# A change to a kernel

A Trainium2 kernel in raw Bass. Each change is traced through the code before it is run; then its result is given, and at the end why.

## The inputs

From the reference program:

~~~python
kernel_name = 'mk_decoder_preln_d2_seqx_r4_d52c7d'
~~~

The reference program's inputs, by name, type and shape:

~~~text
x: float32 [2, 1024, 256]
ctx_1024: float32 [2, 64, 256]
L0_attn_Wq: float32 [256, 1024]
L0_attn_Wkv: float32 [256, 2048]
L0_attn_Wo: float32 [1024, 256]
L0_attn_bo: float32 [256]
L0_attn_rel_emb: float32 [32, 16]
L0_xattn_Wq: float32 [256, 512]
L0_xattn_Wk: float32 [256, 512]
L0_xattn_Wv: float32 [256, 512]
L0_xattn_Wo: float32 [512, 256]
L0_xattn_bo: float32 [256]
L0_ffn_norm_weight: float32 [256]
L0_ffn_gate_weight: bfloat16 [8, 256]
L0_ffn_gate_bias: bfloat16 [8]
L0_ffn_mlp1_weight: bfloat16 [8, 512, 256]
L0_ffn_mlp1_bias: bfloat16 [8, 512]
L0_ffn_mlp2_weight: bfloat16 [8, 256, 256]
L0_ffn_mlp2_bias: bfloat16 [8, 256]
L1_attn_la_wqs: float32 [16, 256, 64]
L1_attn_la_wks: float32 [16, 256, 64]
L1_attn_la_wvs: float32 [16, 256, 64]
L1_attn_la_pw: float32 [1024, 256]
L1_attn_la_pb: float32 [256]
L1_attn_la_g: float32 [256]
L1_attn_la_b: float32 [256]
L1_attn_lf_w1: float32 [256, 1024]
L1_attn_lf_b1: float32 [1024]
L1_attn_lf_w2: float32 [1024, 256]
L1_attn_lf_b2: float32 [256]
L1_attn_lf_g: float32 [256]
L1_attn_lf_b: float32 [256]
L1_attn_sa_wqs: float32 [16, 256, 64]
L1_attn_sa_wks: float32 [16, 256, 64]
L1_attn_sa_wvs: float32 [16, 256, 64]
L1_attn_sa_pw: float32 [1024, 256]
L1_attn_sa_pb: float32 [256]
L1_attn_sa_g: float32 [256]
L1_attn_sa_b: float32 [256]
L1_attn_pf_w1: float32 [256, 1024]
L1_attn_pf_b1: float32 [1024]
L1_attn_pf_w2: float32 [1024, 256]
L1_attn_pf_b2: float32 [256]
L1_attn_pf_g: float32 [256]
L1_attn_pf_b: float32 [256]
L1_xattn_W_qa: float32 [8, 256, 256]
L1_xattn_b_qa: float32 [8, 256]
L1_xattn_W_ka: float32 [8, 256, 256]
L1_xattn_b_ka: float32 [8, 256]
L1_xattn_W_va: float32 [8, 256, 256]
L1_xattn_b_va: float32 [8, 256]
L1_xattn_W_qt: float32 [8, 256, 256]
L1_xattn_b_qt: float32 [8, 256]
L1_xattn_W_kt: float32 [8, 256, 256]
L1_xattn_b_kt: float32 [8, 256]
L1_xattn_W_vt: float32 [8, 256, 256]
L1_xattn_b_vt: float32 [8, 256]
L1_xattn_W_o: float32 [8, 256, 256]
L1_xattn_b_o: float32 [8, 256]
L1_xattn_W_ffn: float32 [8, 256, 256]
L1_xattn_b_ffn: float32 [8, 256]
L1_xattn_gamma: float32 [8, 256]
L1_xattn_beta: float32 [8, 256]
L1_xattn_gating_factor: float32 [8]
L1_ffn_Wg: float32 [256, 8]
L1_ffn_A: float32 [8, 256, 16]
L1_ffn_B: float32 [8, 16, 256]
~~~

## The kernel

This version passes the check below. Parts that the changes do not touch are left out, as marked.

~~~python
import math
from contextlib import ExitStack, contextmanager
import numpy as np
import concourse.bass as bass
from concourse import mybir
F32 = mybir.dt.float32
F32R = mybir.dt.float32r
BF16 = mybir.dt.bfloat16
ALU = mybir.AluOpType
ACT = mybir.ActivationFunctionType
AX = mybir.AxisListType
P = 128
D = 256
KC = D // P
B, T = 2, 1024
N = B * T
CH = 512
NT = CH // P
NCH = N // CH
EPS = 1e-5
H0, DH = 16, 64
HP = H0 // 2
NKEY = 64
XH, WIN = 8, 4
# ... lines 25 to 27 left out
SEG = 32
FF = 1024
EH, EHD = 8, 32
# ... lines 31 to 34 left out
class Signals:
    def __init__(self, nc, ctx, phase):
        self.nc, self.ctx, self.phase, self.made = nc, ctx, phase, {}
    def __call__(self, name):
        if name not in self.made:
            self.made[name] = self.ctx.enter_context(self.nc.semaphore(f"{self.phase}_{name}"))
# ... lines 41 to 47 left out
        self.sig, self.banks, self.units = sig, banks, units
        self.at = {u: i for i, u in enumerate(units)}
# ... lines 50 to 73 left out
def norm_stats(v, sig, ln, x, st, mv, tiles):
    for t in range(tiles):
        v.bn_stats(st[:, t, :], x[:, t, :]).then_inc(sig(f"{ln}_stats"), 1)
    for t in range(tiles):
        v.wait_ge(sig(f"{ln}_stats"), t + 1)
        v.bn_aggr(mv[:, t, :], st[:, t, :]).then_inc(sig(f"{ln}_var"), 1)
def norm_rstd(g, sig, ln, mv, rs, mhalf, tiles):
    g.wait_ge(sig(f"{ln}_var"), tiles)
    g.tensor_scalar(rs[:, 0:tiles], mv[:, 0:tiles, 1], EPS, None, ALU.add).then_inc(sig(f"{ln}_eps"), 1)
    g.wait_ge(sig(f"{ln}_eps"), 1)
    g.tensor_tensor(rs[:, 0:tiles], rs[:, 0:tiles], mhalf[:, 0:tiles], ALU.pow).then_inc(sig(f"{ln}_rstd"), 1)
def norm_apply(v, sig, ln, x, out, mv, rs, tiles):
    v.wait_ge(sig(f"{ln}_rstd"), 1)
    for t in range(tiles):
        v.tensor_scalar(out[:, t, :], x[:, t, :], mv[:, t, 0:1], rs[:, t:t + 1],
                        ALU.subtract, ALU.mult).then_inc(sig(f"{ln}_h"), 1)
# ... lines 90 to 92 left out
        bank = banks.take(pe, f"{stage}", k)
# ... lines 94 to 96 left out
def columns_act(a, sig, banks, stage, cols):
    for k in range(KC):
        a.wait_ge(sig(f"{stage}_ps"), k + 1)
        a.activation(cols[:, k, :], banks(stage, k), ACT.Copy).then_inc(sig(f"{stage}_out"), 1)
def rows_pe(pe, sig, banks, stage, cols, weight, pieces, width=D):
    for u in range(NT // 2):
        bank = banks.take(pe, stage, u)
# ... lines 104 to 109 left out
def top_two(v, sig, name, chain, logits, rev, w, combine):
# ... lines 111 to 131 left out
    v.tensor_tensor(combine[:, :, :], one[:, :, :], two[:, :, :], ALU.add).then_inc(sig(f"{name}_combine"), 1)
# ... lines 133 to 140 left out
def setup(nc, A, S, K, psum):
    with ExitStack() as ctx:
        sig = Signals(nc, ctx, "s")
        def sb(name, shape, dt=F32):
            return ctx.enter_context(nc.sbuf_tensor(f"s_{name}", shape, dt))
# ... lines 146 to 153 left out
        be, wev, bev = sb("be", [P, 4, KC]), sb("wev", [P, 2, KC, D]), sb("bev", [P, D])
# ... lines 155 to 159 left out
        with nc.Block() as block:
            @block.sync
            def _(sp):
                for dst, src in ((emb[:, :], A["rel_emb"]), (hot[:, :], A["hot"])):
                    sp.dma_start(dst, src).then_inc(sig("ld_table"), 16)
                for dst, src in ((ctxT[:, :, :], A["ctxT"]), (pe_[:, :, :], A["posT"]),
                                 (wk[:, :, :], A["b_wk"]), (wv[:, :, :], A["b_wv"])):
                    sp.dma_start(dst, src).then_inc(sig("ld_b"), 16)
                for dst, src in ((we[:, :, :, :], A["e_wk"]), (be[:, :, :], A["e_bk"]), (wev[:, :, :, :], A["e_wv"]),
                                 (bev[:, :], A["e_bv"]), (cs[:, :, :], A["e_kcs"]), (gate[:, :], A["e_gate"])):
                    sp.dma_start(dst, src).then_inc(sig("ld_e"), 16)
                sp.wait_ge(sig("table_out"), 4)
                sp.dma_start(S["table"][:, :], table[:, :]).then_inc(sig("st"), 16)
                sp.wait_ge(sig("zeroed"), 3)
                for wn in range(B * WIN):
                    sp.dma_start(S["vb"][wn, :, :], zero[:, :]).then_inc(sig("st_zero"), 16)
                sp.wait_ge(sig("st_zero"), 16 * B * WIN)
                sp.wait_ge(sig("bv_out"), 1)
                for h in range(XH):
                    dst = S["vb"].rearrange("w (h k) n -> h w k n", h=XH)[h, :, :, h * DH:(h + 1) * DH]
                    sp.dma_start(dst, vrow[:, h * DH:(h + 1) * DH]).then_inc(sig("st"), 16)
                sp.wait_ge(sig("kb_out"), 2)
                sp.dma_start(S["kb"].rearrange("w p n -> p w n"),
                             kb[:, :, :, :].rearrange("p w h k -> p w (h k)")).then_inc(sig("st"), 16)
                sp.wait_ge(sig("ek_out"), 2 * 4)
                sp.dma_start(S["ek"].rearrange("b p n -> p b n"),
                             ek[:, :, :, :, :].rearrange("p b s m k -> p b (s m k)")).then_inc(sig("st"), 16)
                sp.wait_ge(sig("ev_out"), 1)
                sp.dma_start(S["ev"].rearrange("b p n -> p b n"), ev[:, :, :]).then_inc(sig("st"), 16)
                sp.wait_ge(sig("st"), 16 * (1 + XH + 3))
            @block.gpsimd
            def _(g):
                g.memset(zero[:, :], 0.0).then_inc(sig("zeroed"), 1)
                g.memset(kb[:, :, :, :], 0.0).then_inc(sig("zeroed"), 1)
                g.memset(ek[:, :, :, :, :], 0.0).then_inc(sig("zeroed"), 1)
                g.wait_ge(sig("ld_b"), 16 * 4)
                for b in range(B):
                    g.tensor_tensor(hc[:, :, b * NKEY:(b + 1) * NKEY], ctxT[:, :, b * NKEY:(b + 1) * NKEY],
                                    pe_[:, :, :], ALU.add).then_inc(sig("hc"), 1)
            @block.scalar
            def _(a):
                a.dma_start(w[:, :, :], A["a_wqkv"].rearrange("h p n -> p h n")).then_inc(sig("ld_w"), 16)
                for c in range(4):
                    a.wait_ge(sig("table_ps"), c + 1)
                    a.activation(table[:, c * 512:(c + 1) * 512], psum[0:H0, c, :], ACT.Copy).then_inc(sig("table_out"), 1)
                a.wait_ge(sig("ld_w"), 16)
                a.activation(whi[:, :, :], w[:, :, :], ACT.Copy).then_inc(sig("w_hi"), 1)
# ... lines 207 to 216 left out
                a.dma_start(S["wqkv"].rearrange("h p s n -> p s h n")[:, 0, :, :], whi[:, :, :].bitcast(F32)).then_inc(sig("st_w"), 16)
                a.dma_start(S["wqkv"].rearrange("h p s n -> p s h n")[:, 1, :, :], wlo[:, :, :].bitcast(F32)).then_inc(sig("st_w"), 16)
                a.wait_ge(sig("st_w"), 32)
            @block.tensor
            def _(pe):
# ... lines 222 to 225 left out
                pe.wait_ge(sig("hc"), B)
                for hp in range(4):
                    for k in range(KC):
                        last = pe.matmul(psum[:, 4, hp * P:(hp + 1) * P], wk[:, k, hp * P:(hp + 1) * P], hc[:, k, :],
# ... lines 230 to 244 left out
                for s in range(2):
                    for b in range(B):
# ... lines 247 to 252 left out
            def _(v):
                chain = Chain(v, sig("v_chain"))
                v.wait_ge(sig("w_hi"), 1)
                v.tensor_tensor(wlo[:, :, :], w[:, :, :], whi[:, :, :].bitcast(F32), ALU.subtract).then_inc(sig("w_lo"), 1)
# ... lines 257 to 260 left out
                chain(v.tensor_scalar(gate[:, :], gate[:, :], EHD ** -0.5, None, ALU.mult))
                for s in range(2):
                    v.wait_ge(sig("ek_ps"), s + 1)
                    for m in range(KC):
                        i = 2 * s + m
                        for sw, dst in ((0, t1), (1, t2)):
                            chain(v.scalar_tensor_tensor(dst[:, i, :], psum[:, 6 + s, (sw * KC + m) * P:(sw * KC + m + 1) * P],
                                                         be[:, 2 * s + sw, m:m + 1], cs[:, sw, :], ALU.add, ALU.mult))
                        chain(v.tensor_tensor(t1[:, i, :], t1[:, i, :], t2[:, i, :], ALU.add))
                        chain(v.tensor_scalar(t1[:, i, :], t1[:, i, :], gate[:, 0:1] if s else EHD ** -0.5, None, ALU.mult))
                    for h in range(4):
                        rows = slice(h * EHD, (h + 1) * EHD)
                        for b in range(B):
                            last = v.tensor_copy(ek[rows, b, s, :, h * NKEY:(h + 1) * NKEY],
                                                 t1[rows, 2 * s:2 * s + 2, b * NKEY:(b + 1) * NKEY])
                        last.then_inc(sig("ek_out"), 1)
                v.wait_ge(sig("ev_ps"), 1)
                v.tensor_tensor(ev[:, :, :], psum[:, 0, :].rearrange("p (b n) -> p b n", b=B),
                                over_tiles(bev[:, :], B), ALU.add).then_inc(sig("ev_out"), 1)
        sig.clear()
def self_attention(nc, A, S, K, psum):
    ident, mhalf = K["ident"], K["mhalf"]
    tiles = N // P
    with ExitStack() as ctx:
        def sb(name, shape, dt=F32):
            return ctx.enter_context(nc.sbuf_tensor(f"a_{name}", shape, dt))
        hT = [sb("hT_hi", [P, KC, N], F32R), sb("hT_lo", [P, KC, N], F32R)]
        with ExitStack() as inner:
            sig = Signals(nc, inner, "an")
            x = inner.enter_context(nc.sbuf_tensor("an_x", [P, tiles, D], F32))
            h = inner.enter_context(nc.sbuf_tensor("an_h", [P, tiles, D], F32))
            st = inner.enter_context(nc.sbuf_tensor("an_st", [P, tiles, 6], F32))
            mv = inner.enter_context(nc.sbuf_tensor("an_mv", [P, tiles, 2], F32))
            rs = inner.enter_context(nc.sbuf_tensor("an_rs", [P, tiles], F32))
            units = [(k, c) for c in range(NCH) for k in range(KC)]
            with nc.Block() as block:
                @block.sync
                def _(sp):
                    sp.dma_start(x[:, :, :], A["x_rev"].rearrange("(t p) d -> p t d", p=P)).then_inc(sig("ld"), 16)
                @block.gpsimd
                def _(g):
                    norm_rstd(g, sig, "n", mv, rs, mhalf, tiles)
                @block.tensor
                def _(pe):
                    for u, (k, c) in enumerate(units):
                        pe.wait_ge(sig("n_h"), NT * (c + 1))
                        for t in range(NT):
                            last = pe.transpose(psum[:, u, t * P:(t + 1) * P], h[:, c * NT + t, k * P:(k + 1) * P], ident[:, :])
                        last.then_inc(sig("hT_ps"), 1)
                @block.scalar
                def _(a):
                    for u, (k, c) in enumerate(units):
                        a.wait_ge(sig("hT_ps"), u + 1)
                        a.activation(hT[0][:, k, c * CH:(c + 1) * CH], psum[:, u, :], ACT.Copy).then_inc(sig("hT_hi"), 1)
                @block.vector
                def _(v):
                    v.wait_ge(sig("ld"), 16)
                    norm_stats(v, sig, "n", x, st, mv, tiles)
                    norm_apply(v, sig, "n", x, h, mv, rs, tiles)
                    for u, (k, c) in enumerate(units):
                        v.wait_ge(sig("hT_hi"), u + 1)
                        cols = slice(c * CH, (c + 1) * CH)
                        v.tensor_tensor(hT[1][:, k, cols], psum[:, u, :], hT[0][:, k, cols].bitcast(F32), ALU.subtract)
# ... lines 324 to 354 stand in the diff
                sp.dma_start(W[:, :, :, :].rearrange("p s k n -> p s (k n)").bitcast(F32),
# ... lines 356 to 377 stand in the diff
                    else:
                        for t in range(NT):
                            tile = slice(b * T + c * CH + t * P, b * T + c * CH + (t + 1) * P)
                            for i, (ws, hs, k) in enumerate(parts):
                                last = pe.matmul(bank[:, t * P:(t + 1) * P], hT[hs][:, k, tile], W[:, ws, k, 2 * P:3 * P],
# ... lines 383 to 436 stand in the diff
                            last = a.activation(Q[0:DH, hl, b, (1 - c) * CH:(2 - c) * CH],
                                                psum[hl * DH:(hl + 1) * DH, u % 8, ::-1], ACT.Copy, scale=-DH ** -0.5)
                        elif what == "k":
                            for half in range(2):
                                last = a.activation(KH[half * DH:(half + 1) * DH, hl, b, c * CH:(c + 1) * CH], rows, ACT.Copy)
# ... lines 442 to 479 stand in the diff
                            tok = slice((1 - c) * CH, (2 - c) * CH)
                            last = v.scalar_tensor_tensor(Q[DH:2 * DH, hl, b, tok], psum[hl * DH:(hl + 1) * DH, u % 8, ::-1],
                                                          -DH ** -0.5, Q[0:DH, hl, b, tok].bitcast(F32), ALU.mult, ALU.subtract)
                        elif what == "k":
                            tok = slice(c * CH, (c + 1) * CH)
# ... lines 485 to 533 stand in the diff
            queues = [pairs[i::2] for i in range(2)]
            @block.sync
            def _(sp):
                for dst, src in queues[0]:
                    sp.dma_start(dst, src).then_inc(loaded, 16)
                sp.wait_ge(loaded, 16 * len(pairs))
            @block.scalar
            def _(a):
                for dst, src in queues[1]:
                    a.dma_start(dst, src).then_inc(loaded, 16)
                a.wait_ge(loaded, 16 * len(pairs))
        nc.gpsimd.sem_clear(loaded)
        nc.all_engine_barrier()
def cross_and_mixture(nc, A, S, K, psum):
    ident, identb, mhalf, rev = K["ident"], K["identb"], K["mhalf"], K["rev"]
    with ExitStack() as ctx:
        sig = Signals(nc, ctx, "b")
        def sb(name, shape, dt=F32):
            return ctx.enter_context(nc.sbuf_tensor(f"b_{name}", shape, dt))
        wo, bwq, bwo = sb("wo", [P, HP, D]), sb("wq", [P, KC, 512]), sb("bwo", [P, 4, D])
        w1 = sb("w1", [P, KC, E0 * 2 * I0], BF16)
        w2b, w2 = sb("w2b", [P, E0, KC, D], BF16), sb("w2", [P, E0, KC, D])
        gw, gb = sb("gw", [P, KC, E0], BF16), sb("gb", [P, E0], BF16)
        b1b, b1 = sb("b1b", [P, E0, 2, KC], BF16), sb("b1", [P, E0, 2, KC])
        b2b, b2 = sb("b2b", [E0, D], BF16), sb("b2", [E0, D])
        bo_a, bo_b, nw = sb("bo_a", [P, D]), sb("bo_b", [P, D]), sb("nw", [P, D])
        load(nc, [(wo[:, :, :], A["a_wo"]), (bwq[:, :, :], A["b_wq"]), (bwo[:, :, :], A["b_wo"]),
                  (w1[:, :, :], A["m_w1"]), (w2b[:, :, :, :], A["m_w2"]), (gw[:, :, :], A["m_gw"]),
                  (gb[:, :], A["m_gb"]), (b1b[:, :, :, :], A["m_b1"]), (b2b[:, :], A["m_b2"]),
                  (bo_a[:, :], A["a_bo"]), (bo_b[:, :], A["b_bo"]), (nw[:, :], A["m_nw"])])
        with nc.Block() as block:
            @block.vector
            def _(v):
                v.tensor_copy(w2[:, :, :, :], w2b[:, :, :, :])
                v.tensor_copy(b2[:, :], b2b[:, :])
                v.tensor_copy(b1[:, :, 0, :], b1b[:, :, 0, :])
                v.tensor_scalar(b1[:, :, 1, :], b1b[:, :, 1, :], 1.0, None, ALU.add)
        oT = sb("oT", [P, HP, CH])
        x, h, x1, x2 = (sb(n, [P, NT, D]) for n in ("x", "h", "x1", "x2"))
        hT = sb("hT", [P, KC, CH])
        st, mv, rs = sb("st", [P, NT, 6]), sb("mv", [P, NT, 2]), sb("rs", [P, NT])
# ... lines 575 to 578 left out
        pT = sb("pT", [P, CH])
# ... lines 580 to 596 left out
        with nc.Fori(0, B) as b, nc.Fori(0, 2) as half, turn(nc, sig) as block:
            c = b * 2 + half
            def rows(t):
                return t[bass.ds(c * CH, CH), :].rearrange("(t p) d -> p t d", p=P)
            @block.sync
            def _(sp):
                sp.dma_start(x[:, :, :], rows(A["x"])).then_inc(sig("ld_x"), 16)
                sp.dma_start(oT[:, :, :], S["oT"][:, :, bass.ds(c * CH, CH)].rearrange("h p n -> p h n")).then_inc(sig("ld_o"), 16)
                sp.dma_start(kb[:, :, :], S["kb"][bass.ds(c * 2, 2), :, :].rearrange("w p n -> p w n")).then_inc(sig("ld_kv"), 16)
                sp.dma_start(vb[:, :, :], S["vb"][bass.ds(c * 2, 2), :, :].rearrange("w p n -> p w n")).then_inc(sig("ld_kv"), 16)
                sp.wait_ge(sig("x3"), 1)
                sp.dma_start(rows(S["x3"]), h[:, :, :]).then_inc(sig("st"), 16)
                grid = S["x3p"].rearrange("(b i h t l) d -> b h l i t d", b=B, i=SEG, h=2, t=NT)
                for l in range(4):
                    sp.dma_start(grid[bass.ds(b, 1), bass.ds(half, 1), l, :, :, :].rearrange("b h i t d -> (b h i) t d"),
                                 h[l * SEG:(l + 1) * SEG, :, :]).then_inc(sig("st"), 16)
                sp.wait_ge(sig("st"), 16 * 5)
            @block.tensor
            def _(pe):
                pe.wait_ge(sig("ld_o"), 16)
                rows_pe(pe, sig, banks, "ay", oT, wo, HP)
                columns_pe(pe, sig, banks, "bT", h, ident, "bn_h", NT)
# ... lines 619 to 627 left out
                for t in range(NT):
                    for m in range(4):
                        cols = slice(t * P + m * 2 * WK, t * P + (m + 1) * 2 * WK)
# ... lines 631 to 635 left out
                for t in range(NT):
                    last = pe.transpose(bank[:, t * P:(t + 1) * P],
                                        pr[:, t * XH:(t + 1) * XH, :].rearrange("p g k -> p (g k)"), ident[:, :])
# ... lines 639 to 661 left out
                def up(e):
                    for n in range(4):
                        m, part = n // 2, n % 2
                        bank = banks.take(pe, "m1", 4 * e + n)
                        at = e * 2 * I0 + part * I0 + m * P
# ... lines 667 to 699 left out
            def _(a):
                columns_act(a, sig, banks, "bT", hT)
                for m in range(4):
                    a.wait_ge(sig("bq_ps"), m + 1)
                    a.activation(qT[:, m, :], banks("bq", m), ACT.Copy, scale=DH ** -0.5).then_inc(sig("bq_out"), 1)
# ... lines 705 to 707 left out
                a.activation(pT[:, :], banks("bp", 0), ACT.Copy).then_inc(sig("bp_out"), 1)
                for m in range(4):
                    a.wait_ge(sig("bv_ps"), m + 1)
                    a.activation(bo[:, m, :], banks("bv", m), ACT.Copy).then_inc(sig("bv_out"), 1)
                for k in range(KC):
                    a.wait_ge(sig("mT_ps"), k + 1)
                    a.activation(nT[:, k, :], banks("mT", k).bitcast(BF16)[:, 0:CH], ACT.Copy).then_inc(sig("mT_out"), 1)
# ... lines 715 to 723 left out
                a.activation(cT[:, :], banks("mc", 0)[0:E0, :], ACT.Copy).then_inc(sig("mc_out"), 1)
# ... lines 725 to 727 left out
            def _(g):
                g.wait_ge(sig("ld_x"), 16)
                g.tensor_tensor(x[:, :, :], x[:, :, :], over_tiles(bo_a[:, :], NT), ALU.add).then_inc(sig("x_bo"), 1)
                norm_rstd(g, sig, "bn", mv, rs, mhalf, NT)
                g.wait_ge(sig("ay_out"), 2)
                g.tensor_tensor(x[:, :, :], x1[:, :, :], over_tiles(bo_b[:, :], NT), ALU.add).then_inc(sig("x1_bo"), 1)
                g.wait_ge(sig("b_inv"), 1)
                g.tensor_tensor(pr[:, :, :], pr[:, :, :], spread(mx[:, :], WK), ALU.mult).then_inc(sig("b_probs"), 1)
                norm_rstd(g, sig, "mn", mv, rs, mhalf, NT)
                g.wait_ge(sig("m_ss"), NT)
                g.tensor_scalar(ss[:, :], ss[:, :], 1.0 / D, EPS, ALU.mult, ALU.add).then_inc(sig("m_ms"), 1)
                g.wait_ge(sig("m_ms"), 1)
                g.tensor_tensor(ss[:, :], ss[:, :], mhalf[:, 0:NT], ALU.pow).then_inc(sig("m_rms"), 1)
                for j in range(2 * E0):
# ... lines 742 to 744 left out
                    g.tensor_tensor(gs[:, j % 2, :], gate[:, j % 2, :], sg[:, j % 2, :], ALU.mult).then_inc(sig("m_gs"), 1)
                g.wait_ge(sig("m_out"), 1)
                g.tensor_tensor(h[:, :, :], x2[:, :, :], mo[:, :, :], ALU.add).then_inc(sig("x3"), 1)
            @block.vector
            def _(v):
                chain = Chain(v, sig("v_chain"))
                def add_rows(stage, base, ready, out):
                    v.wait_ge(sig(ready), 1)
                    for u in range(2):
                        v.wait_ge(sig(f"{stage}_ps"), u + 1)
                        v.tensor_tensor(out[:, 2 * u:2 * u + 2, :], banks(stage, u).rearrange("p (t d) -> p t d", t=2),
                                        base[:, 2 * u:2 * u + 2, :], ALU.add).then_inc(sig(f"{stage}_out"), 1)
# ... lines 757 to 763 left out
                v.tensor_tensor(pr[:, :, :], s, spread(mx[:, :], WK), ALU.subtract).then_inc(sig("bs_out"), 1)
                v.wait_ge(sig("b_exp"), 1)
                chain(v.tensor_reduce(mx[:, :], pr[:, :, :], AX.X, ALU.add))
                v.reciprocal(mx[:, :], mx[:, :]).then_inc(sig("b_inv"), 1)
# ... lines 768 to 770 left out
                for t in range(NT):
                    v.wait_ge(sig("mn_h"), t + 1)
                    v.scalar_tensor_tensor(junk[:, t, :], xc[:, t, :], 1.0, xc[:, t, :], ALU.mult, ALU.mult,
                                           accum_out=ss[:, t:t + 1]).then_inc(sig("m_ss"), 1)
                v.wait_ge(sig("m_rms"), 1)
                for t in range(NT):
                    v.scalar_tensor_tensor(nr[:, t, :], xc[:, t, :], ss[:, t:t + 1], nw[:, :],
                                           ALU.mult, ALU.mult).then_inc(sig("m_normed"), 1)
                v.wait_ge(sig("mg_ps"), 1)
                v.tensor_tensor(lg[:, :, :], banks("mg", 0)[:, 0:NT * E0].rearrange("p (t e) -> p t e", t=NT),
                                over_tiles(gb[:, :], NT), ALU.add).then_inc(sig("mg_out"), 1)
# ... lines 782 to 784 left out
                def clipped(j):
# ... lines 786 to 789 left out
                    v.tensor_scalar(gate[:, j % 2, :], banks("m1", 2 * j), b1[:, e, 0, m:m + 1], LIMIT,
                                    ALU.add, ALU.min).then_inc(sig("m_gate"), 1)
# ... lines 792 to 794 left out
                    v.tensor_scalar(lin[:, j % 2, :], banks("m1", 2 * j + 1), b1[:, e, 1, m:m + 1], LIMIT + 1.0,
                                    ALU.add, ALU.min).then_inc(sig("m1_out"), 2)
                def activated(j):
# ... lines 798 to 802 left out
                    v.scalar_tensor_tensor(act[:, e % 2, m, :], lin[:, j % 2, :], 1.0 - LIMIT, gs[:, j % 2, :],
                                           ALU.max, ALU.mult).then_inc(sig("m_act"), 1)
# ... lines 805 to 829 left out
def group_attention(nc, A, S, K, psum, ph, normed_first):
    ident, mhalf, eye = K["ident"], K["mhalf"], K["eye"]
    src = S["x3"] if normed_first else S["a2p"]
    with ExitStack() as ctx:
        sig = Signals(nc, ctx, ph)
        def sb(name, shape, dt=F32):
            return ctx.enter_context(nc.sbuf_tensor(f"{ph}_{name}", shape, dt))
# ... lines 837 to 850 left out
        oT = sb("oT", [P, HP, CH])
        st, mv, rs = sb("st", [P, NT, 6]), sb("mv", [P, NT, 2]), sb("rs", [P, NT])
        h1 = qT
        with nc.Block() as block:
            @block.gpsimd
            def _(g):
                g.memset(blocks[:, :, :, :], 0.0)
# ... lines 858 to 863 left out
        with nc.Fori(0, B) as b, nc.Fori(0, 2) as half, turn(nc, sig) as block:
            c = b * 2 + half
            def rows(t):
                return t[bass.ds(c * CH, CH), :].rearrange("(t p) d -> p t d", p=P)
            @block.sync
            def _(sp):
                sp.dma_start(x[:, :, :] if normed_first else e[:, :, :], rows(src)).then_inc(sig("ld_x"), 16)
                if not normed_first:
                    sp.dma_start(x[:, :, :], rows(S["x3p"])).then_inc(sig("ld_res"), 16)
                sp.wait_ge(sig("result"), 1)
                if normed_first:
                    grid = S["a2p"].rearrange("(b i h t l) d -> b h l i t d", b=B, i=SEG, h=2, t=NT)
                    for l in range(4):
                        sp.dma_start(grid[bass.ds(b, 1), bass.ds(half, 1), l, :, :, :].rearrange("b h i t d -> (b h i) t d"),
                                     z[l * SEG:(l + 1) * SEG, :, :]).then_inc(sig("st"), 16)
                    sp.wait_ge(sig("st"), 16 * 4)
                else:
                    sp.dma_start(rows(S["x4p"]), z[:, :, :]).then_inc(sig("st"), 16)
                    sp.wait_ge(sig("st"), 16)
            @block.tensor
            def _(pe):
# ... lines 885 to 902 left out
                def scores(t):
                    for par in range(2):
                        bank = banks.take(pe, "ds", 2 * t + par)
                        half_rows = slice(par * DH, (par + 1) * DH)
                        for m in range(HP):
                            for s in range(P // SEG):
                                tok = slice(t * P + s * SEG, t * P + (s + 1) * SEG)
                                last = pe.matmul(bank[s * SEG:(s + 1) * SEG, m * SEG:(m + 1) * SEG],
                                                 qT[half_rows, m, tok], kT[half_rows, m, tok], start=True, stop=True)
                        last.then_inc(sig("ds_ps"), 1)
                def values(t):
                    pe.wait_ge(sig("d_blocks"), t + 1)
                    pe.wait_ge(sig("dv_out"), 2 * (t + 1))
                    for n in range(2):
                        bank = banks.take(pe, "do", 2 * t + n)
                        for i in range(4):
                            m = 4 * n + i
                            for par in range(2):
                                last = pe.matmul(bank[par * DH:(par + 1) * DH, i * P:(i + 1) * P],
                                                 val[:, t, (2 * m + par) * DH:(2 * m + par + 1) * DH],
                                                 blocks[:, t % 2, par * HP + m, :], start=True, stop=True)
                        last.then_inc(sig("do_ps"), 1)
# ... lines 925 to 941 left out
            def _(a):
# ... lines 943 to 966 left out
            def _(g):
# ... lines 968 to 997 left out
            def _(v):
# ... lines 999 to 1016 left out
                def inverse(t):
                    v.wait_ge(sig("d_exp"), t + 1)
                    chain(v.tensor_reduce(mx[:, t % 2, :], pr[:, t % 2, :, :], AX.X, ALU.add))
                    v.reciprocal(mx[:, t % 2, :], mx[:, t % 2, :]).then_inc(sig("d_inv"), 1)
                def transposed(t):
# ... lines 1022 to 1024 left out
                    for s in range(P // SEG):
                        part = slice(s * SEG, (s + 1) * SEG)
# ... lines 1027 to 1047 left out
def context_and_low_rank(nc, A, S, K, psum, out):
    ident, mhalf, rev = K["ident"], K["mhalf"], K["rev"]
    with ExitStack() as ctx:
        sig = Signals(nc, ctx, "e")
        def sb(name, shape, dt=F32):
            return ctx.enter_context(nc.sbuf_tensor(f"e_{name}", shape, dt))
# ... lines 1054 to 1068 left out
        pT = sb("pT", [P, EH, CH])
        oT = sb("oT", [P, KC, CH])
        st, mv, rs = sb("st", [P, NT, 6]), sb("mv", [P, NT, 2]), sb("rs", [P, NT])
# ... lines 1072 to 1081 left out
        with nc.Fori(0, B) as b, nc.Fori(0, 2) as half, turn(nc, sig) as block:
            c = b * 2 + half
            @block.sync
            def _(sp):
                sp.dma_start(x[:, :, :], S["x4p"][bass.ds(c * CH, CH), :].rearrange("(t p) d -> p t d", p=P)).then_inc(sig("ld_x"), 16)
                sp.dma_start(cs[:, :, :].rearrange("p s n -> p (s n)"),
                             A["e_cs"][bass.ds(half, 1), :, :].rearrange("a p n -> (a p) n")).then_inc(sig("ld_cs"), 16)
                sp.dma_start(ek[:, :, :, :].rearrange("p s m k -> p (s m k)"),
                             S["ek"][bass.ds(b, 1), :, :].rearrange("a p n -> (a p) n")).then_inc(sig("ld_kv"), 16)
                sp.dma_start(ev[:, :], S["ev"][bass.ds(b, 1), :, :].rearrange("a p n -> (a p) n")).then_inc(sig("ld_kv"), 16)
                sp.wait_ge(sig("fo_out"), 2)
                grid = out.rearrange("b (j h t l) d -> b h l j t d", j=SEG, h=2, t=NT)
                for l in range(4):
                    sp.dma_start(grid[bass.ds(b, 1), bass.ds(half, 1), l, :, :, :].rearrange("b h j t d -> (b h j) t d"),
                                 h[l * SEG:(l + 1) * SEG, :, :]).then_inc(sig("st"), 16)
                sp.wait_ge(sig("st"), 16 * 4)
            @block.tensor
            def _(pe):
# ... lines 1100 to 1110 left out
                def scores(i):
                    t, m = i // KC, i % KC
                    bank = banks.take(pe, "es", i).rearrange("p (h k) -> p h k", h=4)
                    for s in range(2):
                        last = pe.matmul(bank[:, :, s * NKEY:(s + 1) * NKEY], qT[:, s, m, t * P:(t + 1) * P],
                                         ek[:, s, m, :].rearrange("p (h k) -> p h k", h=4), start=True, stop=True)
                    last.then_inc(sig("es_ps"), 1)
# ... lines 1118 to 1154 left out
            def _(a):
# ... lines 1156 to 1161 left out
                for i in range(NU):
                    t, m = i // KC, i % KC
                    a.wait_ge(sig("es_out"), i + 1)
                    part = pr[:, t, 4 * m:4 * m + 4, :]
# ... lines 1166 to 1179 left out
            def _(g):
                norm_rstd(g, sig, "en", mv, rs, mhalf, NT)
                g.wait_ge(sig("en_h"), NT)
                g.tensor_tensor(hb[:, :, :], h[:, :, :], over_tiles(vec[:, 0, :], NT), ALU.add).then_inc(sig("h_bo"), 1)
                for i in range(4):
                    s, m = i // 2, i % 2
                    g.wait_ge(sig("eq_out"), 2 * (i + 1))
                    g.tensor_tensor(qT[:, s, m, :], qT[:, s, m, :], turned[:, i % 2, :], ALU.add).then_inc(sig("e_q"), 1)
                for i in range(NU):
                    t, m = i // KC, i % KC
                    g.wait_ge(sig("e_inv"), i + 1)
                    part = pr[:, t, 4 * m:4 * m + 4, :]
                    g.tensor_tensor(part, part, spread(mx[:, i, :], P), ALU.mult).then_inc(sig("e_probs"), 1)
                chain = Chain(g, sig("g_chain"))
                norm_rstd(g, sig, "yn", mv, rs, mhalf, NT)
                g.wait_ge(sig("yn_h"), NT)
                chain(g.tensor_tensor(h[:, :, :], h[:, :, :], over_tiles(vec[:, 1, :], NT), ALU.mult))
                g.tensor_tensor(h[:, :, :], h[:, :, :], over_tiles(vec[:, 2, :], NT), ALU.add).then_inc(sig("e_xn"), 1)
                norm_rstd(g, sig, "fn", mv, rs, mhalf, NT)
            @block.vector
            def _(v):
# ... lines 1201 to 1205 left out
                for n in range(8):
# ... lines 1207 to 1210 left out
                    dst = turned[:, n // 2 % 2, :] if sw else qT[:, s, m, :]
# ... lines 1212 to 1219 left out
                def inverse(i):
                    t, m = i // KC, i % KC
                    v.wait_ge(sig("e_exp"), i + 1)
                    chain(v.tensor_reduce(mx[:, i, :], pr[:, t, 4 * m:4 * m + 4, :], AX.X, ALU.add))
                    v.reciprocal(mx[:, i, :], mx[:, i, :]).then_inc(sig("e_inv"), 1)
# ... lines 1225 to 1261 left out
def program(nc, A, out):
    def scratch(name, shape, dt=F32):
        return nc.dram_tensor(name, shape, dt, kind="Internal").ap()
    S = {"table": scratch("table", [H0, 2 * T]), "wqkv": scratch("wqkv", [HP, P, 2, KC * 3 * P]),
# ... lines 1266 to 1269 left out
    with ExitStack() as ctx:
        K = {name: ctx.enter_context(nc.sbuf_tensor(name, shape, dt))
             for name, shape, dt in (("ident", [P, P], F32), ("identb", [P, P], BF16), ("eye", [P, SEG], F32),
                                     ("rev", [P, E0], F32), ("mhalf", [P, N // P], F32))}
        psum = ctx.enter_context(nc.psum_tensor("psum", [P, 8, 512], F32))
        load(nc, [(K["ident"][:, :], A["ident"]), (K["eye"][:, :], A["eye"]), (K["rev"][:, :], A["rev"])])
        with nc.Block() as block:
            @block.vector
            def _(v):
                v.tensor_copy(K["identb"][:, :], K["ident"][:, :])
                v.memset(K["mhalf"][:, :], -0.5)
# ... lines 1281 to 1294 left out
def _tables():
# ... lines 1296 to 1312 left out
    return {"hot": hot, "posT": _pieces(sinus.T), "e_kcs": rotary(np.tile(np.arange(NKEY), B)), "e_cs": cs,
            "ident": np.eye(P, dtype=f32), "eye": np.tile(np.eye(SEG, dtype=f32), (P // SEG, 1)),
# ... lines 1315 to 1319 left out
def _layout(i):
# ... lines 1321 to 1326 left out
    def turned(names):
        ws, bs = [], []
# ... lines 1329 to 1377 left out
~~~

## The check

Each version is built for the chip and then run in the instruction-level simulator with its race detector on. The run must end, and the outputs must be finite and agree with the reference within bounds. A version can fail by a data race, a semaphore race, a deadlock, NaN or inf, wrong values, a read of memory that it has not written, or a refusal by the build. The simulator fills memory that was never written with NaN and refuses most reads of bytes that still belong to an earlier tile.

## Change 1, to the kernel above

~~~diff
--- before.py
+++ after.py
@@ -324,31 +324,34 @@
             sig.clear()
         sig = Signals(nc, ctx, "a")
         KT = T // P
+        GQ = 2 * P
+        GS = 2 * GQ // P
         W = sb("W", [P, 2, KC, 3 * P], F32R)
         Q = sb("Q", [P, 2, B, T], F32R)
         KH = sb("KH", [P, 2, B, T], F32R)
         KL = sb("KL", [P, 2, B, T], F32R)
-        V = sb("V", [P, B, KT, 2, 2 * DH], F32R)
+        V = sb("V", [P, B, KT, P])
         strip = sb("strip", [P, 2, STRIP])
         RING = 4
         sm = sb("sm", [P, RING, T])
-        mn, rsum = sb("mn", [P, 2 * RING]), sb("rsum", [P, 2 * RING])
-        GQ = 2 * P
-        PH, PL = sb("PH", [P, 2, KT, GQ], F32R), sb("PL", [P, 2, KT, GQ], F32R)
-        tmp = sb("tmp", [DH, 2, GQ])
+        mn, rsum = sb("mn", [P, 2 * GS]), sb("rsum", [P, 2 * GS])
+        pT = sb("pT", [P, 2, 2, KT, GQ])
+        inv = sb("inv", [P, 2, GQ])
         o = sb("o", [P, B, T])
         proj = []
         for b in range(B):
             proj += [(what, b, c) for c in range(2) for what in ("q", "k")] + [("v", b, c) for c in range(2)]
-        steps = [(hl, b, qt) for hl in range(2) for b in range(B) for qt in range(KT)]
-        NS, NG = len(steps), len(steps) // 2
-        LEAD = 4
+        steps = [(b, qt, hl) for b in range(B) for qt in range(KT) for hl in range(2)]
+        NS, NG = len(steps), len(steps) // GS
         def load_strip(eng, hp, hl):
             row = S["table"][bass.ds(hp * 2 + hl, 1), :]
             band = bass.AP(row.tensor, row.offset, [[1, P], [1, STRIP]])
             eng.dma_start(strip[:, hl, :], band).then_inc(sig(f"ld_strip{hl}"), 16)
         def scores_bank(n):
             return psum[:, 2 * (n % 2):2 * (n % 2) + 2, :].rearrange("p b n -> p (b n)")
+        def probs(n, j):
+            _, qt, hl = steps[n]
+            return pT[:, n // GS % 2, hl, 4 * j:4 * j + 4, (qt % 2) * P:(qt % 2 + 1) * P]
         with nc.Fori(0, HP) as hp, turn(nc, sig) as block:
             @block.sync
             def _(sp):
@@ -356,22 +359,22 @@
                              S["wqkv"][bass.ds(hp, 1), :, :, :].rearrange("a p s n -> p (a s) n")).then_inc(sig("ld_w"), 16)
                 load_strip(sp, hp, 0)
                 load_strip(sp, hp, 1)
-                for i, (hl, b) in enumerate((hl, b) for hl in range(2) for b in range(B)):
-                    sp.wait_ge(sig("o_out"), 4 * (i + 1))
-                    sp.dma_start(S["oT"][bass.ds(hp, 1), hl * DH:(hl + 1) * DH, b * T:(b + 1) * T].rearrange("a p n -> (a p) n"),
-                                 o[hl * DH:(hl + 1) * DH, b, :]).then_inc(sig("st"), 16)
-                sp.wait_ge(sig("st"), 16 * 4)
+                for b in range(B):
+                    sp.wait_ge(sig("o_out"), NG // B * (b + 1))
+                    sp.dma_start(S["oT"][bass.ds(hp, 1), :, b * T:(b + 1) * T].rearrange("a p n -> (a p) n"),
+                                 o[:, b, :]).then_inc(sig("st"), 16)
+                sp.wait_ge(sig("st"), 16 * B)
             @block.tensor
             def _(pe):
                 pe.wait_ge(sig("ld_w"), 16)
                 for u, (what, b, c) in enumerate(proj):
                     if u >= 8:
-                        pe.wait_ge(sig("proj_lo"), u - 7)
+                        pe.wait_ge(sig("proj_out"), u - 7)
                     bank = psum[:, u % 8, :]
                     tok = slice(b * T + c * CH, b * T + (c + 1) * CH)
+                    parts = [(ws, hs, k) for ws, hs in ((0, 0), (1, 0), (0, 1)) for k in range(KC)]
                     if what in "qk":
                         col = slice(0, P) if what == "q" else slice(P, 2 * P)
-                        parts = [(ws, hs, k) for ws, hs in ((0, 0), (1, 0), (0, 1)) for k in range(KC)]
                         for i, (ws, hs, k) in enumerate(parts):
                             last = pe.matmul(bank, W[:, ws, k, col], hT[hs][:, k, tok],
                                              start=i == 0, stop=i == len(parts) - 1)
@@ -383,54 +386,63 @@
                                                  start=i == 0, stop=i == len(parts) - 1)
                     last.then_inc(sig("proj_ps"), 1)
                 def scores(n):
-                    hl, b, qt = steps[n]
+                    b, qt, hl = steps[n]
                     if n >= 2:
                         pe.wait_ge(sig("biased"), n - 1)
                     else:
-                        pe.wait_ge(sig("proj_lo"), len(proj))
+                        pe.wait_ge(sig("proj_out"), len(proj))
                     for c in range(2):
                         for part, kk in enumerate((KH, KL)):
                             last = pe.matmul(psum[:, 2 * (n % 2) + c, :], Q[:, hl, b, qt * P:(qt + 1) * P],
                                              kk[:, hl, b, c * CH:(c + 1) * CH], start=part == 0, stop=part == 1)
                     last.then_inc(sig("scores"), 1)
                 def transposed(n):
-                    pe.wait_ge(sig("scaled"), n + 1)
-                    for j in range(2):
+                    pe.wait_ge(sig("exps"), n + 1)
+                    for j, emptied in enumerate(("pT_act", "pT_dve")):
                         if n >= 1:
-                            pe.wait_ge(sig("p_lo"), 2 * (n - 1) + j + 1)
-                        elif n == 0:
-                            pe.wait_ge(sig("proj_lo"), len(proj))
+                            pe.wait_ge(sig(emptied), n)
                         for k in range(4):
                             kt = 4 * j + k
                             last = pe.transpose(psum[:, 4 + j, k * P:(k + 1) * P], sm[:, n % RING, kt * P:(kt + 1) * P], ident[:, :])
                         last.then_inc(sig("p_ps"), 1)
-                def values(g):
-                    hl, b, _ = steps[2 * g]
-                    pe.wait_ge(sig("p_lo"), 4 * (g + 1))
-                    if g >= 2:
-                        pe.wait_ge(sig("o_out"), g - 1)
-                    for kt in range(KT):
-                        for part, pp in enumerate((PH, PL)):
-                            last = pe.matmul(psum[:, 6 + g % 2, 0:GQ], V[:, b, kt, hl, :], pp[:, g % 2, kt, :],
-                                             start=kt == 0 and part == 0, stop=kt == KT - 1 and part == 1)
-                    last.then_inc(sig("o_ps"), 1)
-                for n in range(LEAD):
-                    scores(n)
+                def values(g, part):
+                    b = steps[GS * g][0]
+                    if part == 0:
+                        pe.wait_ge(sig("pT_act"), GS * (g + 1))
+                        pe.wait_ge(sig("pT_dve"), GS * (g + 1))
+                        if g >= 2:
+                            pe.wait_ge(sig("o_out"), g - 1)
+                    per = KT // GS
+                    for kt in range(part * per, (part + 1) * per):
+                        for hl in range(2):
+                            rows = slice(hl * DH, (hl + 1) * DH)
+                            last = pe.matmul(psum[rows, 6 + g % 2, 0:GQ], V[:, b, kt, rows], pT[:, g % 2, hl, kt, :],
+                                             start=kt == 0, stop=kt == KT - 1)
+                    if part == GS - 1:
+                        pe.wait_ge(sig("inverse"), g + 1)
+                        for i in range(GS):
+                            t, hl = i // 2, i % 2
+                            at = g % 2 * GS + i
+                            last = pe.matmul(psum[hl * DH:(hl + 1) * DH, 6 + g % 2, GQ + t * P:GQ + (t + 1) * P],
+                                             rsum[:, at:at + 1].broadcast_to([P, DH]), ident[:, :], start=True, stop=True)
+                        last.then_inc(sig("o_ps"), 1)
+                scores(0)
+                scores(1)
                 for n in range(NS):
-                    if n + LEAD < NS:
-                        scores(n + LEAD)
+                    if n >= GS:
+                        values(n // GS - 1, n % GS)
                     transposed(n)
-                    if n % 2 and n >= 3:
-                        values((n - 3) // 2)
-                values(NG - 1)
+                    if n + 2 < NS:
+                        scores(n + 2)
+                for part in range(GS):
+                    values(NG - 1, part)
             @block.scalar
             def _(a):
                 for u, (what, b, c) in enumerate(proj):
                     a.wait_ge(sig("proj_ps"), u + 1)
                     bank = psum[:, u % 8, :]
                     if what == "v":
-                        last = a.activation(V[:, b, c * NT:(c + 1) * NT, :, 0:DH],
-                                            bank.rearrange("p (t h d) -> p t h d", t=NT, h=2), ACT.Copy)
+                        last = a.activation(V[:, b, c * NT:(c + 1) * NT, :], bank.rearrange("p (t n) -> p t n", t=NT), ACT.Copy)
                     for hl in range(2):
                         rows = psum[hl * DH:(hl + 1) * DH, u % 8, :]
                         if what == "q":
@@ -442,38 +454,31 @@
                     last.then_inc(sig("proj_hi"), 1)
                 def exps(n):
                     a.wait_ge(sig("biased"), n + 1)
+                    at = n % (2 * GS)
+                    if n >= 2 * GS:
+                        a.wait_ge(sig("o_ps"), n // GS - 1)
                     a.activation(sm[:, n % RING, :], sm[:, n % RING, :], ACT.Exp, scale=-1.0,
-                                 bias=mn[:, n % 8:n % 8 + 1], accum_out=rsum[:, n % 8:n % 8 + 1]).then_inc(sig("exps"), 1)
-                def second_half(g):
+                                 bias=mn[:, at:at + 1], accum_out=rsum[:, at:at + 1]).then_inc(sig("exps"), 1)
+                def spread_inverse(g):
                     a.wait_ge(sig("o_ps"), g + 1)
                     if g >= 2:
                         a.wait_ge(sig("o_out"), g - 1)
-                    a.activation(tmp[:, g % 2, :], psum[DH:2 * DH, 6 + g % 2, 0:GQ], ACT.Copy).then_inc(sig("o_low"), 1)
+                    a.activation(inv[:, g % 2, :], psum[:, 6 + g % 2, GQ:2 * GQ], ACT.Copy).then_inc(sig("inv_out"), 1)
                 exps(0)
-                exps(1)
                 for n in range(NS):
-                    if n + 2 < NS:
-                        exps(n + 2)
-                    g = n // 2
-                    if n % 2 == 0 and g >= 2:
-                        a.wait_ge(sig("o_ps"), g - 1)
-                    for j in range(2):
-                        a.wait_ge(sig("p_ps"), 2 * n + j + 1)
-                        a.activation(PH[:, g % 2, 4 * j:4 * j + 4, (n % 2) * P:(n % 2 + 1) * P],
-                                     psum[:, 4 + j, :].rearrange("p (k q) -> p k q", k=4), ACT.Copy).then_inc(sig("p_hi"), 1)
-                    if n % 2 == 0 and n >= 4:
-                        second_half((n - 4) // 2)
-                second_half(NG - 2)
-                second_half(NG - 1)
+                    if n + 1 < NS:
+                        exps(n + 1)
+                    g = n // GS
+                    if n % GS == 0 and g >= 2:
+                        spread_inverse(g - 2)
+                    a.wait_ge(sig("p_ps"), 2 * n + 1)
+                    a.activation(probs(n, 0), psum[:, 4, :].rearrange("p (k q) -> p k q", k=4), ACT.Copy).then_inc(sig("pT_act"), 1)
+                spread_inverse(NG - 2)
+                spread_inverse(NG - 1)
             @block.vector
             def _(v):
                 for u, (what, b, c) in enumerate(proj):
                     v.wait_ge(sig("proj_hi"), u + 1)
-                    bank = psum[:, u % 8, :]
-                    if what == "v":
-                        last = v.tensor_tensor(V[:, b, c * NT:(c + 1) * NT, :, DH:2 * DH],
-                                               bank.rearrange("p (t h d) -> p t h d", t=NT, h=2),
-                                               V[:, b, c * NT:(c + 1) * NT, :, 0:DH].bitcast(F32), ALU.subtract)
                     for hl in range(2):
                         rows = psum[hl * DH:(hl + 1) * DH, u % 8, :]
                         if what == "q":
@@ -485,49 +490,42 @@
                             for half in range(2):
                                 part = slice(half * DH, (half + 1) * DH)
                                 last = v.tensor_tensor(KL[part, hl, b, tok], rows, KH[part, hl, b, tok].bitcast(F32), ALU.subtract)
-                    last.then_inc(sig("proj_lo"), 1)
+                    if what == "v":
+                        v.sem_inc(sig("proj_out"), 1)
+                    else:
+                        last.then_inc(sig("proj_out"), 1)
                 def biased(n):
-                    hl, b, qt = steps[n]
+                    b, qt, hl = steps[n]
                     if n >= RING:
                         v.wait_ge(sig("p_ps"), 2 * (n - RING + 1))
                     v.wait_ge(sig("scores"), n + 1)
-                    if n % (2 * KT) == 0:
+                    if n < 2:
                         v.wait_ge(sig(f"ld_strip{hl}"), 16)
+                    at = n % (2 * GS)
                     v.tensor_tensor_reduce(out=sm[:, n % RING, :], in0=scores_bank(n), in1=strip[:, hl, qt * P:qt * P + T],
                                            scale=1.0, scalar=HUGE, op0=ALU.add, op1=ALU.min,
-                                           accum_out=mn[:, n % 8:n % 8 + 1]).then_inc(sig("biased"), 1)
-                def inverse(n):
-                    v.wait_ge(sig("exps"), n + 1)
-                    v.reciprocal(rsum[:, n % 8:n % 8 + 1], rsum[:, n % 8:n % 8 + 1]).then_inc(sig("inverse"), 1)
-                def add_halves(g):
-                    hl, b, qt = steps[2 * g]
-                    v.wait_ge(sig("o_low"), g + 1)
-                    v.tensor_tensor(o[hl * DH:(hl + 1) * DH, b, qt * P:qt * P + GQ], psum[0:DH, 6 + g % 2, 0:GQ],
-                                    tmp[:, g % 2, :], ALU.add).then_inc(sig("o_out"), 1)
-                for n in range(3):
-                    biased(n)
-                inverse(0)
+                                           accum_out=mn[:, at:at + 1]).then_inc(sig("biased"), 1)
+                def normed(g):
+                    b, qt, _ = steps[GS * g]
+                    v.wait_ge(sig("inv_out"), g + 1)
+                    v.tensor_tensor(o[:, b, qt * P:qt * P + GQ], psum[:, 6 + g % 2, 0:GQ], inv[:, g % 2, :],
+                                    ALU.mult).then_inc(sig("o_out"), 1)
+                biased(0)
+                biased(1)
                 for n in range(NS):
-                    if n + 3 < NS:
-                        biased(n + 3)
-                    if n + 1 < NS:
-                        inverse(n + 1)
-                    g = n // 2
-                    for j in range(2):
-                        v.wait_ge(sig("p_hi"), 2 * n + j + 1)
-                        dst = (slice(None), g % 2, slice(4 * j, 4 * j + 4), slice((n % 2) * P, (n % 2 + 1) * P))
-                        v.tensor_tensor(PL[dst], psum[:, 4 + j, :].rearrange("p (k q) -> p k q", k=4),
-                                        PH[dst].bitcast(F32), ALU.subtract).then_inc(sig("p_lo"), 1)
-                    if n % 2 == 0 and n >= 4:
-                        add_halves((n - 4) // 2)
-                add_halves(NG - 2)
-                add_halves(NG - 1)
-            @block.gpsimd
-            def _(g):
-                for n in range(NS):
-                    g.wait_ge(sig("inverse"), n + 1)
-                    g.tensor_scalar(sm[:, n % RING, :], sm[:, n % RING, :], rsum[:, n % 8:n % 8 + 1], None,
-                                    ALU.mult).then_inc(sig("scaled"), 1)
+                    if n + 2 < NS:
+                        biased(n + 2)
+                    g = n // GS
+                    if n % GS == GS - 1:
+                        v.wait_ge(sig("exps"), GS * (g + 1))
+                        part = rsum[:, g % 2 * GS:(g % 2 + 1) * GS]
+                        v.reciprocal(part, part).then_inc(sig("inverse"), 1)
+                    if n % GS == 0 and g >= 2:
+                        normed(g - 2)
+                    v.wait_ge(sig("p_ps"), 2 * n + 2)
+                    v.tensor_copy(probs(n, 1), psum[:, 5, :].rearrange("p (k q) -> p k q", k=4)).then_inc(sig("pT_dve"), 1)
+                normed(NG - 2)
+                normed(NG - 1)
 def load(nc, pairs):
     with nc.semaphore("load") as loaded:
         with nc.Block() as block:
~~~

### Trace

1. Hunks in order.
- Hunk 1: `V` becomes plain F32 `[P,B,KT,P]`; `PH`, `PL`, `tmp` give way to `pT [P,2,2,KT,GQ]` and `inv [P,2,GQ]`; `GS`=4; `steps` is reordered to (b,qt,hl); NS=32, NG=8; `probs` is added.
- Hunk 2: the `o` store uses two DMAs; `proj_lo` becomes `proj_out`; `parts` is hoisted.
- Hunk 3: `transposed` waits on `exps`, `pT_act`, `pT_dve`; `values` is split in four parts and gains broadcast matmuls into banks 6/7, columns 256..511; the PE loop and the ScalarE `V` copy change.
- Hunk 4: `exps` gains an `o_ps` wait; `spread_inverse` is new; ScalarE empties bank 4; the VectorE `V` low part is removed.
- Hunk 5: `v.sem_inc(proj_out)` for v units; `normed`, a grouped reciprocal, VectorE empties bank 5; the GpSimd block is removed.

2. Space. `pT` is 2·2·8·256·4 = 32 KiB, equal to `PH`+`PL`. `V` shrinks from 16 KiB to 8 KiB. The total falls.

3. Deadlock by hand.
- PE order: scores(0), scores(1), transposed(0), scores(2), and so on.
- transposed(0) needs `exps`≥1, from biased(0). scores(2) needs `biased`≥1.
- VectorE at n=0 runs biased(2), which needs `scores`≥3; PE issues scores(2) after transposed(0), which needs nothing more from VectorE.
- transposed(1) needs `pT_dve`≥1, given after biased(2). ScalarE does exps(1) and then the copy for n=0.
- PE n=4: values(0,0) needs `pT_*`≥4. VectorE n=3 first does biased(5), needing `scores`≥6 (PE n=3) and `p_ps`≥4, then `exps`≥4. All are available.
- PE n=7: values(0,3) needs `inverse`≥1 (VectorE n=3) and gives `o_ps`=1 before transposed(7). ScalarE n=7 runs exps(8), waiting `o_ps`≥1, before copy 7. values(0,3) does not need copy 7, so no cycle.
- PE n=12: values(2,0) needs `o_out`≥1, from normed(0) at VectorE n=8, after spread_inverse(0) at ScalarE n=8.
- Tail: normed runs for g=0..5 in the loop, plus 6 and 7, so `o_out`=8. SP waits for 4 and 8. No stall is found.

4. The `proj_out` increments. Units per b are q,k,q,k,v,v, so u=4,5,10,11 are v units. For these, VectorE does `v.wait_ge(proj_hi, u+1)` and then `v.sem_inc(proj_out, 1)`, with no datapath instruction carrying the increment. Can it overtake the increment of unit 3?
- Unit 3 is a k unit. Its increment rides on `last`, the fourth `KL` subtraction, and fires at completion.
- The Trainium skill, "PSUM — Partial Sum Buffer", states that a sequencer instruction only waits for earlier instructions to be dispatched, not completed, so such an increment can fire while they are still in flight.
- `proj_hi`≥5 comes from ScalarE's copy of unit 4, which depends only on `proj_ps`≥5. It does not depend on VectorE's unit 3.
- VectorE has no wait on `proj_out` between unit 3's `then_inc` and the two `sem_inc` lines.
- The two kinds of increment are therefore unordered. With units 0..2 complete (value 3), the `sem_inc` of unit 4 or unit 3's completion can each raise the value to 4.

5. Which wait is affected? `pe.wait_ge(proj_out, u-7)` for u=8..11 waits for 1,2,3,4.
- u=11 waits for 4 and then writes bank 11%8=3, the bank that unit 3's VectorE subtraction reads.
- The value 4 can be met by units {0,1,2,3} or by {0,1,2,4}. Lower thresholds can likewise be reached with sequencer increments while engine work is pending.
- In the second case PE overwrites bank 3 while VectorE still reads it.
- This structure exists on every trip of `hp` and comes before any attention step. The wait for 12 in scores(0) needs every increment and is sound.
- The ambiguous wait is met before the bank access that follows from it, which makes it a semaphore race first.

6. `sm` ring. biased(n) overwrites slot n%4 after `p_ps`≥2(n−3), which is transposed(n−4) complete. For n=4 that is 2. Exp to transpose is ordered by `exps`≥n+1. The removed GpSimd block took the `inverse` wait and `scaled`; nothing still waits on `scaled`.

7. `mn` and `rsum`.
- biased(8) writes `mn[0]` after `p_ps`≥10, which follows exps(4) complete and hence exps(0).
- exps(8) writes `rsum[0]` after `o_ps`≥1, the completion of the broadcast matmuls of g=0. Those waited `inverse`≥1, so the reciprocal is covered as well.
- For n=31 the wait is `o_ps`≥6, group 5, which used columns 4..7 last.
- The reciprocal at n=3 waits `exps`≥4. These close.

8. `pT` reuse.
- ScalarE writes slot 0 at n=8 after spread_inverse(0) waited `o_ps`≥1.
- VectorE writes at n=8 after normed(0) waited `inv_out`≥1, which follows `o_ps`≥1.
- All 2×8×256 columns of a slot are written over four steps before `pT_*`≥4(g+1).

9. Banks.
- Banks 4 and 5 are rewritten after `pT_act`/`pT_dve`≥n and are read by one engine each.
- In bank 6+g%2, ScalarE reads after `o_ps`, VectorE after `inv_out`, and PE rewrites after `o_out`≥g−1.
- First use of banks 4..7 follows the wait for `proj_out`≥12 in scores(0), in PE order. Matmuls complete in program order per the Trainium skill, "TensorE: Matmul & The Clock Gate".
- `inv` slot reuse waits `o_out`≥g−1.

10. Accumulation. hl=0 writes partitions 0..63 and hl=1 writes 64..127, which are different quadrants, so the two `start` flags do not clash. The broadcast matmuls have `start=True` in the same bank, but come after kt=7. They clear bits only, and the finished sums stay.

11. Values. Step i in a group has t=i//2 and hl=i%2, matching `steps`. The product gives out[m,n] = rsum[n], the inverse per query column. `o` columns start at qt·P with qt=0,2,4,6. `ld_strip{hl}` is waited at n=0 and n=1 for hl=0 and hl=1.

12. Operands. `V` and `pT` are both F32 in SBUF. The stationary operand `broadcast_to([P, DH])` has a zero step; the Trainium skill does not say whether TensorE accepts it. The printed lines do not show `sem_inc` used elsewhere. Both leave some chance of a refusal that cannot be decided here.

13. Weighing. No deadlock, unwritten read or index fault appears. The broadcast operand is an undecided build risk. The fault shown by the printed lines is in steps 4 and 5: `proj_out` mixes completion increments with sequencer increments that nothing orders, and the wait for 4 at u=11 can be met by different increments. The bank 3 conflict is a consequence and comes second. The forecast is a semaphore race on `proj_out`.

Verdict before the run: it fails with a semaphore race (chance of passing: 27 in 100).

### Result

The version failed with a semaphore race.

~~~text
SemaphoreRace: PE (I-666) waits for semaphore $138 a_proj_out >= 1, which can be met by DVE (I-1649) (incremented it to 1) and also by DVE (I-1664) (incremented it to 5): on hardware the wait may pass after either.
~~~

## Trying a fix

Steps 4 and 5 found this fault. The message shows PE's wait for `a_proj_out` >= 1, at u=8: DVE I-1649 is unit 0's increment, and I-1664, reaching 5, is unit 4's unordered `sem_inc`. The repair must take v units from this count and use ScalarE's `proj_hi` for them.

~~~diff
--- before.py
+++ after.py
@@ -391,5 +391,6 @@
                         pe.wait_ge(sig("biased"), n - 1)
                     else:
-                        pe.wait_ge(sig("proj_out"), len(proj))
+                        pe.wait_ge(sig("proj_hi"), len(proj))
+                        pe.wait_ge(sig("proj_out"), sum(what != "v" for what, _, _ in proj))
                     for c in range(2):
                         for part, kk in enumerate((KH, KL)):
@@ -491,7 +492,5 @@
                                 part = slice(half * DH, (half + 1) * DH)
                                 last = v.tensor_tensor(KL[part, hl, b, tok], rows, KH[part, hl, b, tok].bitcast(F32), ALU.subtract)
-                    if what == "v":
-                        v.sem_inc(sig("proj_out"), 1)
-                    else:
+                    if what != "v":
                         last.then_inc(sig("proj_out"), 1)
                 def biased(n):
~~~

All `proj_out` increments now ride on VectorE subtractions, eight in total. The waits for 1 to 4 still name units 0 to 3, which are q or k units. Before attention, `proj_hi` >= 12 covers `V` and the banks of the v units, while `proj_out` >= 8 covers the subtractions. Neither new wait can form a cycle. The broadcast stationary operand and any later fault that the first one hid remain the main risks. Chance of passing: 81 in 100.

The patched version passed the check.

The run confirms that the patched version passes. It was not run on a chip and tests neither hunk alone. The patch cures the fault and gives up no part of the change: `V` stays on ScalarE, and no bare increment reaches `proj_out`. "The repair must take v units from this count" is too strong: `v.wait_ge(sig("proj_out"), u)` before each `sem_inc` would order it too.

## Why change 1 failed

The Trainium skill, "PSUM — Partial Sum Buffer", gives the rule: a sequencer instruction waits only for earlier instructions to be dispatched, not completed. Before the change the `V` subtraction on VectorE carried the v units' `proj_lo` increment, so every increment fired at completion.

A chip is exposed too (not run). Early increments of units 4 and 5 weaken the waits for 1 to 4 by up to two units, while the wait for 12 still needs every increment. PE can then write a bank that VectorE is still reading, which that page says raises `PSUM_COLLISION`.

The trace in hindsight. Step 4 decided it, and it holds. Steps 5 and 13 put the weight on the wait for 4 at u=11 and bank 3. The message reports the wait for 1, at u=8, bank 8%8=0, which step 5 covered only with "Lower thresholds can likewise be reached". Step 12's doubts are settled for the build: the failing version built with `sem_inc`, and the zero-step `broadcast_to([P, DH])` operand stands unchanged in the patched version; its behaviour on a chip is not run. The bank 3 conflict was a consequence and goes with the repair.

To carry over. When a change puts a bare `sem_inc` on a semaphore that engine instructions also increment at completion, test every partial-count wait on it, because the sequencer increment is not by itself ordered after the completion of earlier instructions. An increment that the wait did not count is safe when it is ordered after that wait, or after the increments that the wait counted.
